# Gated cross-attention, then a shared and top-two routed expert feed-forward layer

A Trainium2 kernel in raw Bass, and a series of changes to it. Each change is traced through the code, then its result is given.

Eight batches first go through layer norm and cross-attention, software-pipelined across the engines by `over_batches`; most fp32 matmul operands are split into a rounded HI part, copied on the Scalar engine, and a LO remainder, subtracted on the Vector engine or Pool. A feed-forward stage then runs 31 tiles of 256 rows: eight through the shared expert, then 23 through routed experts, whose numbers are read from `etab`. Routing is computed during the first shared tiles: the Vector engine picks two experts per token, Pool builds slot numbers, and Pool scatters rows by indirect DMA into `xg`. Buffers made with `sb_attn` give their bytes to later tensors, among them `raw`, which holds the expert weights. All ordering between engines and DMAs is by explicit semaphores.

## The inputs

The reference program's inputs, by name, type and shape:

~~~text
x: float32 [8, 256, 256]
ctx_768: float32 [8, 120, 192]
g_xattn: float32 [1]
g_ffn: float32 [1]
L0_xattn_Wq: float32 [256, 512]
L0_xattn_Wk: float32 [192, 512]
L0_xattn_Wv: float32 [192, 512]
L0_xattn_Wout: float32 [512, 256]
L0_xattn_bout: float32 [256]
L0_ffn_gate_w: float32 [256, 8]
L0_ffn_w_gate: float32 [8, 256, 512]
L0_ffn_w_up: float32 [8, 256, 512]
L0_ffn_w_down: float32 [8, 512, 256]
L0_ffn_ws_gate: float32 [256, 512]
L0_ffn_ws_up: float32 [256, 512]
L0_ffn_ws_down: float32 [512, 256]
~~~

## The kernel

This version passes the check below. Parts that the changes do not touch are left out, as marked.

~~~python
from contextlib import ExitStack
import concourse.bass as bass
from concourse import mybir
F32 = mybir.dt.float32
F32R = mybir.dt.float32r
U32 = mybir.dt.uint32
I32 = mybir.dt.int32
ALU = mybir.AluOpType
ACT = mybir.ActivationFunctionType
AX = mybir.AxisListType
P = 128
HEADS = 8
DH = 64
PAIRS = HEADS // 2
EPS = 1e-5
HI, LO = 0, 1
PASSES = ((HI, HI), (HI, LO), (LO, HI))
def build(nc, x, ctx_in, g_xattn, g_ffn, wq, wk, wv, wo, bout, gate_w, w_gate, w_up, w_down,
          ws_gate, ws_up, ws_down, out):
    B, S, H = x.shape
    _, M, C = ctx_in.shape
    INNER = HEADS * DH
    KT = H // P
    CT = 2
    CP = C // CT
    QT = S // P
    MT = INNER // P
    T = B * QT
    SCALE = DH ** -0.5
    N = B * S
    E, _, D = w_gate.shape
    KD = D // P
    TOP = 2
    R = QT * P
    SHARED = N // R
    ROUTED = N * TOP // R + E - 1
    TILES = SHARED + ROUTED
    SLOT_STEPS = 2 + 2 * 4
    LAST_PAIR = TILES // 2 * 2 - 2
    CUTS = SHARED - 2
    RW = H + 2
    IDC, WC = H, H + 1
    GW = 2 * KT * D
    RAW = GW + KD * H
    EARLY = 7
    xg = nc.dram_tensor("xg", (ROUTED * R, RW), F32, kind="Internal").ap()
    es = ExitStack()
    early = ExitStack()
    with es:
        def sb(name, shape, dt=F32):
            return es.enter_context(nc.sbuf_tensor(name, shape, dt))
        def sb_attn(name, shape, dt=F32):
            return early.enter_context(nc.sbuf_tensor(name, shape, dt))
        def sem(name):
            return es.enter_context(nc.semaphore(name))
        psum = es.enter_context(nc.psum_tensor("psum", [P, 8, 512], F32))
        SCORES = [psum[:, 0:2], psum[:, 2:4]]
        TURNED = [psum[:, 6:8], psum[:, 4:6]]
        BA0, BA1, BB0, BB1, BC0, BC1, BD, BE = (psum[:, n] for n in range(8))
        GATE, UP = [psum[:, 0], psum[:, 2]], [psum[:, 1], psum[:, 3]]
        YB, TXB = [psum[:, 4, 0:H], psum[:, 5, 0:H]], psum[:, 6]
        ident = sb("ident", [P, P])
        half = sb("half", [P, QT])
        gx = sb("gx", [P, 2])
        tg = sb("tg", [P, 2])
        xr = [sb(f"xr{k}", [P, T, RW]) for k in range(TOP)]
        xn2 = sb("xn2", [P, QT, H])
        x2T = sb("x2T", [P, 2, KT, S], F32R)
# ... lines 69 to 78 left out
        more = sb("more", [P, E, E])
        count_i = sb("count_i", [P, ROUTED], I32)
        count = sb("count", [P, ROUTED])
        count_r = sb("count_r", [P, E])
        etab = sb("etab", [1, ROUTED + 2], I32)
        pos = sb("pos", [P, TOP, T], U32)
        pad = sb("pad", [P, QT, RW])
        wstage = sb_attn("wstage", [P, 4, 1024])
# ... lines 87 to 107 left out
        pT = sb_attn("pT", [M, 2, HEADS, S], F32R)
        oT = sb_attn("oT", [P, 2, PAIRS, S], F32R)
        rows = sb_attn("rows", [P, T, H])
        early.close()
        wgu = [sb(f"wgu{h}", [P, 2, 2 * KT, D // 2], F32R) for h in range(2)]
        wdn = [sb(f"wdn{h}", [P, 2, KD // 2, H], F32R) for h in range(2)]
        xin = sb("xin", [P, 2, QT, RW])
        tx = [sb(f"tx{n}", [P, 2, KT, R], F32R) for n in range(2)]
        meta = sb("meta", [P, 2, QT, 2])
        hid = sb("hid", [P, 2, 2 * R])
        hs = [sb(f"hs{h}", [P, 2, KD // 2, R], F32R) for h in range(2)]
        ys = sb("ys", [P, 2, QT, H])
        small = [sb_attn(f"small{n}", [P, T]) for n in range(6)]
        score = sb_attn("score", [P, T, E])
        shift = sb_attn("shift", [P, T, E])
        sel = [sb_attn(f"sel{k}", [P, T, E]) for k in range(TOP)]
        mask = sb_attn("mask", [P, T, E])
        inside = sb_attn("inside", [P, T, E])
        total = sb_attn("total", [P, T, E])
        cum = [sb_attn(f"cum{n}", [P, T, E]) for n in range(2)]
        slot = sb_attn("slot", [P, T, E])
        picked = [sb_attn(f"picked{k}", [P, T, E]) for k in range(TOP)]
        tokens_e = sb_attn("tokens_e", [P, E])
        square = sb_attn("square", [P, E, E])
        square2 = sb_attn("square2", [P, E, E])
# ... lines 133 to 150 left out
        whi_ready = sem("whi_ready")
        wlo_ready = sem("wlo_ready")
        stat_step = sem("stat_step")
        stat_ready = sem("stat_ready")
# ... lines 155 to 182 left out
        s_added = sem("s_added")
        pad_ready, id_ready = sem("pad_ready"), sem("id_ready")
        s_gw, gw_hi, gw_lo = sem("s_gw"), sem("gw_hi"), sem("gw_lo")
        stat2_step, stat2_ready, stat2_passed = sem("stat2_step"), sem("stat2_ready"), sem("stat2_passed")
        var2_passed, rstd2_step, rstd2_ready = sem("var2_passed"), sem("rstd2_step"), sem("rstd2_ready")
        xn2_ready, row0_ready, row1_ready = sem("xn2_ready"), sem("row0_ready"), sem("row1_ready")
        x2_done, x2_hi, x2_lo = sem("x2_done"), sem("x2_hi"), sem("x2_lo")
        l_done, l_ready = sem("l_done"), sem("l_ready")
        route_step = sem("route_step")
        shifted, expd = sem("shifted"), sem("expd")
        mask_ready, prefix_done = sem("mask_ready"), sem("prefix_done")
        counts_ready, slot_step = sem("counts_ready"), sem("slot_step")
        pos_ready, etab_ready = sem("pos_ready"), sem("etab_ready")
        tx_done, tx_hi, tx_lo = sem("tx_done"), sem("tx_hi"), sem("tx_lo")
        gu_done, silu_ready, h_ready = sem("gu_done"), sem("silu_ready"), sem("h_ready")
        h_hi, h_lo = sem("h_hi"), sem("h_lo")
        d_done, y_ready = sem("d_done"), sem("y_ready")
        w_hi = [sem(f"w_hi{g}") for g in range(4)]
        w_lo = [sem(f"w_lo{g}") for g in range(4)]
        meta_ready, pool_passed = sem("meta_ready"), sem("pool_passed")
        def f32(ap):
            return ap.bitcast(F32)
        def flat(ap):
            return ap.rearrange("p a b -> p (a b)")
        def group_raw(e, g):
            w = raw[:, bass.ds(e, 1)].squeeze(1)
            if g < 2:
                return w[:, 0:GW].rearrange("p (a n) -> p a n", n=D)[:, :, g * (D // 2):(g + 1) * (D // 2)]
            n = KD // 2 * H
            return w[:, GW + (g - 2) * n:GW + (g - 1) * n].rearrange("p (a n) -> p a n", n=H)
        def group_split(g, part):
            return (wgu[g] if g < 2 else wdn[g - 2])[:, part]
        def expert(eng, t):
            return eng.value_load(etab[0:1, bass.ds(t - SHARED, 1)], min_val=0, max_val=E - 1)
        def over_tiles(eng, step, routed_from_here=None):
            def peeled(t):
                step(t, t % 2, lambda d: t + d >= SHARED)
# ... lines 220 to 229 left out
        def over_routed(eng, step):
            with eng.Fori(SHARED // 2, LAST_PAIR // 2) as u:
                for p in range(2):
                    step(u * 2 + p, p, lambda d: True)
            for t in range(LAST_PAIR, TILES):
                step(t, t % 2, lambda d: True)
        def cuts(t, routed):
            return t - CUTS if routed else 1
        def has(n):
            return not isinstance(n, int) or 0 <= n < B
        def is_last(b):
            return isinstance(b, int) and b == B
        def over_batches(eng, step, before_last=None):
            step(0)
            step(1)
            with eng.Fori(2, B - 2) as b:
                step(b)
            for b in range(B - 2, B + 1):
                if b == B and before_last:
                    before_last()
                step(b)
        def exists(t):
            return not isinstance(t, int) or t < TILES
        block = es.enter_context(nc.Block())
        @block.sync
        def _(sp):
            def load_expert(sp, e):
                gate, up, down = (w_gate[e], w_up[e], w_down[e]) if e < E else (ws_gate, ws_up, ws_down)
                for n, w in enumerate((gate, up)):
                    sp.dma_start(raw[:, e, n * KT * D:(n + 1) * KT * D].rearrange("p (k d) -> p k d", d=D),
                                 w.rearrange("(k p) d -> p k d", p=P)).then_inc(s_raw[e], 16)
                sp.dma_start(raw[:, e, GW:RAW].rearrange("p (m h) -> p m h", h=H),
                             down.rearrange("(m p) h -> p m h", p=P)).then_inc(s_raw[e], 16)
            x_rows = x.rearrange("b (j p) h -> p (b j) h", p=P)
            sp.dma_start(rows[:, 0:QT], x_rows[:, 0:QT]).then_inc(s_x0, 16)
            def load_matrix(n, w, k):
                part = w.shape[0] // k
                sp.dma_start(wstage[0:part, n].rearrange("p (k n) -> p k n", k=k),
                             w.rearrange("(k p) n -> p k n", k=k)).then_inc(s_w[n], 16)
# ... lines 269 to 281 left out
            def store_rows(b):
                sp.wait_ge(y_added, b + 1)
                sp.dma_start(out[bass.ds(b * S, S)].rearrange("(j p) h -> p j h", p=P),
                             rows[:, bass.ds(b * QT, QT)]).then_inc(s_rows, 16)
            def shared_rows(t):
                sp.dma_start(xin[:, t % 2, :, 0:H], xr[0][:, t * QT:(t + 1) * QT, 0:H]).then_inc(x_loaded[t % 2], 16)
            def residual(t):
                sp.dma_start(ys[:, t % 2], out[t * R:(t + 1) * R].rearrange("(j q) h -> q j h", q=P)) \
                    .then_inc(s_res[t % 2], 16)
            def slot_rows(start, p):
                sp.dma_start(xin[:, p], xg[bass.ds(start, R)].rearrange("(j q) c -> q j c", q=P)) \
                    .then_inc(x_loaded[p], 16)
# ... lines 294 to 303 left out
            later = {0: (6, 5), 1: (4,), 2: (3,), 3: (2,), 4: (1,), 5: (0,)}
            for t in range(SHARED):
                sp.wait_ge(tx_done, t + 1)
                if t + 2 < SHARED:
                    shared_rows(t + 2)
                if t + 1 < SHARED:
                    if t >= 1:
                        sp.wait_ge(s_stored[(t + 1) % 2], 16 * ((t + 1) // 2))
                    residual(t + 1)
                for e in later.get(t, ()):
                    if e == 1:
                        sp.wait_ge(etab_ready, 1)
                    load_expert(sp, e)
                if t == SHARED - 2:
                    sp.wait_ge(s_slots, 16 * TOP * T)
                    slot_rows(0, 0)
                    sp.wait_ge(tx_done, SHARED)
                    slot_rows(R, 1)
                sp.wait_ge(y_ready, t + 1)
                sp.dma_start(out[t * R:(t + 1) * R].rearrange("(j q) h -> q j h", q=P), ys[:, t % 2]) \
                    .then_inc(s_stored[t % 2], 16)
            def refill(t, p, routed):
                if exists(t + 2):
                    start = t * R + (2 * R - N)
                    if not isinstance(t, int):
                        start = sp.snap(start)
                    sp.wait_ge(tx_done, t + 1)
# ... lines 331 to 334 left out
            sp.wait_ge(s_added, 16 * QT * ROUTED)
        @block.gpsimd
        def _(pool):
            nc.gpsimd.memset(ident[:], 0.0).then_inc(const_ready, 1)
            nc.gpsimd.memset(half[:], -0.5).then_inc(const_ready, 1)
            pool.wait_ge(const_ready, 2)
            nc.gpsimd.affine_select(out=ident[:], in_=ident[:], compare_op=ALU.not_equal, fill=1.0,
                                    base=0, pattern=[[-1, P]], channel_multiplier=1).then_inc(ident_ready, 1)
            pool.dma_start(gx[:, 0:1], g_xattn.partition_broadcast(P)).then_inc(s_g, 16)
            pool.dma_start(gx[:, 1:2], g_ffn.partition_broadcast(P)).then_inc(s_g, 16)
            pool.dma_start(bias[:], bout.partition_broadcast(P)).then_inc(s_b, 16)
            def context(n):
                pool.wait_ge(cT_done, n)
                nc.gpsimd.tensor_copy(cbuf[:], crow[:, bass.ds(n, 1)].squeeze(1)).then_inc(ctx_ready, 1)
            def prepare(n):
                pool.wait_ge(stat_ready, n + 1)
                pool.sem_inc(var_passed, 1)
                nc.gpsimd.tensor_scalar(vare[:], mv[:, :, 1], EPS, None, ALU.add).then_inc(rstd_step, 1)
                pool.wait_ge(rstd_step, n + 1)
                nc.gpsimd.tensor_tensor(rstd[:], vare[:], half[:], ALU.pow).then_inc(rstd_ready, 1)
            def prepare2(n):
                pool.wait_ge(stat2_ready, n + 1)
                pool.sem_inc(pool_passed, 1)
                nc.gpsimd.tensor_scalar(vare2[:], mv2[:, :, 1], EPS, None, ALU.add).then_inc(rstd2_step, 1)
                pool.wait_ge(rstd2_step, n + 1)
                nc.gpsimd.tensor_tensor(rstd2[:], vare2[:], half[:], ALU.pow).then_inc(rstd2_ready, 1)
            def keep_rows(n):
                pool.wait_ge(xn2_ready, n + 1)
                nc.gpsimd.tensor_copy(xr[1][:, bass.ds(n * QT, QT), 0:H], xn2[:]).then_inc(row1_ready, 1)
            def normalise(b, j):
                pool.wait_ge(rden_ready, QT * b + j + 1)
                nc.gpsimd.tensor_tensor(prob[:, j], prob[:, j], rden[:, j].unsqueeze(2).to_broadcast([P, HEADS, M]),
                                        ALU.mult).then_inc(norm_ready, 1)
            def add_bias(b):
                pool.wait_ge(xn_ready, b + 1)
                r = rows[:, bass.ds(b * QT, QT)]
                nc.gpsimd.tensor_tensor(r, r, bias[:].unsqueeze(1).to_broadcast([P, QT, H]),
                                        ALU.add).then_inc(biased, 1)
            def step(b):
                if has(b - 2):
# ... lines 375 to 386 left out
            prepare(0)
            nc.gpsimd.memset(f32(kz[:]), 0.0).then_inc(zero_ready, 1)
            pool.wait_ge(s_c, 16)
            context(0)
            nc.gpsimd.memset(f32(vz[:]), 0.0).then_inc(zero_ready, 1)
            nc.gpsimd.memset(pad[:], 0.0).then_inc(pad_ready, 1)
            pool.wait_ge(pad_ready, 1)
            nc.gpsimd.iota(pad[:, :, IDC].bitcast(I32), pattern=[[P, QT]], base=N, channel_multiplier=1) \
                .then_inc(pad_ready, 1)
            for k in range(TOP):
                nc.gpsimd.iota(xr[k][:, :, IDC].bitcast(I32), pattern=[[P, T]], base=0, channel_multiplier=1) \
                    .then_inc(id_ready, 1)
            nc.gpsimd.memset(ones[:], 1.0).then_inc(const_ready, 1)
            for t in (more, before):
                nc.gpsimd.memset(t[:], 1.0).then_inc(const_ready, 1)
            nc.gpsimd.iota(count_i[:], pattern=[[1, ROUTED]], base=0, channel_multiplier=0).then_inc(const_ready, 1)
            pool.wait_ge(const_ready, 6)
            nc.gpsimd.affine_select(out=more[:], in_=more[:], compare_op=ALU.is_gt, fill=0.0, base=0,
                                    pattern=[[-1, E], [1, E]], channel_multiplier=0).then_inc(const_ready, 1)
            nc.gpsimd.affine_select(out=before[:], in_=before[:], compare_op=ALU.is_gt, fill=0.0, base=0,
                                    pattern=[[1, P]], channel_multiplier=-1).then_inc(const_ready, 1)
            prepare(1)
            pool.wait_ge(s_b, 16)
            pool.wait_ge(tanh_ready, 1)
            nc.gpsimd.tensor_scalar(bias[:], bias[:], tg[:, 0:1], None, ALU.mult).then_inc(bias_ready, 1)
            pool.wait_ge(bias_ready, 1)
            over_batches(pool, step)
            split_low_shared = [group_raw(E, g) for g in range(4)]
            for g in (1, 2):
                pool.wait_ge(w_hi[g], 1)
                nc.gpsimd.tensor_tensor(group_split(g, LO), split_low_shared[g], f32(group_split(g, HI)),
                                        ALU.subtract).then_inc(w_lo[g], 1)
            prepare2(B - 1)
            keep_rows(B - 1)
            slot_steps = 0
            src = total
            pool.wait_ge(counts_ready, 1)
            for n, d in enumerate((1, 2, 4, 8)):
                dst = cum[n % 2]
                nc.gpsimd.tensor_copy(dst[:, 0:d], src[:, 0:d]).then_inc(slot_step, 1)
                nc.gpsimd.tensor_tensor(dst[:, d:T], src[:, d:T], src[:, 0:T - d], ALU.add).then_inc(slot_step, 1)
                slot_steps += 2
                pool.wait_ge(slot_step, slot_steps)
                src = dst
            nc.gpsimd.tensor_tensor(slot[:], src[:], total[:], ALU.subtract).then_inc(slot_step, 1)
            pool.wait_ge(slot_step, slot_steps + 1)
            nc.gpsimd.tensor_tensor(slot[:], slot[:], inside[:], ALU.add).then_inc(slot_step, 1)
            pool.wait_ge(id_ready, TOP)
            pool.wait_ge(row0_ready, B)
            pool.wait_ge(row1_ready, B)
            pool.wait_ge(pos_ready, 1)
            pool.wait_ge(s_pad, 16 * ROUTED)
            for j in range(T):
                for k in range(TOP):
                    pool.indirect_dma_start(out=xg, out_offset=bass.IndirectOffsetOnAxis(ap=pos[:, k, j:j + 1], axis=0),
                                            in_=xr[k][:, j, :], in_offset=None).then_inc(s_slots, 16)
            def split_low(number, g, e):
                pool.wait_ge(w_hi[g], number)
                nc.gpsimd.tensor_tensor(group_split(g, LO), group_raw(e, g), f32(group_split(g, HI)),
                                        ALU.subtract).then_inc(w_lo[g], 1)
            def copy_meta(t, p):
                pool.wait_ge(x_loaded[p], (t // 2 + 1) * 16 if isinstance(t, int) else t * 8 + (16 - 8 * p))
                pool.sem_inc(pool_passed, 1)
                nc.gpsimd.tensor_copy(meta[:, p], xin[:, p, :, IDC:RW]).then_inc(meta_ready, 1)
            def tile(t, p, routed):
                if exists(t + 1):
                    e1 = expert(pool, t + 1)
                    split_low(cuts(t + 1, True), 1, e1)
                    split_low(cuts(t + 1, True), 2, e1)
                if isinstance(t, int) or routed(-1):
                    pool.wait_ge(s_added, t * (16 * QT) - 16 * QT * SHARED)
                    pool.sem_inc(pool_passed, 1)
                if exists(t + 1):
                    copy_meta(t + 1, 1 - p)
                pool.wait_ge(y_ready, t + 1)
                pool.sem_inc(pool_passed, 1)
                for j in range(QT):
                    pool.indirect_dma_start(
                        out=out, out_offset=bass.IndirectOffsetOnAxis(ap=meta[:, p, j, 0:1].bitcast(U32), axis=0),
                        in_=ys[:, p, j], in_offset=None, compute_op=ALU.add).then_inc(s_added, 16)
            pool.wait_ge(etab_ready, 1)
            for e in range(E):
# ... lines 469 to 484 left out
        def _(act):
            def matrix_high(n):
                w, part = ((wq_s, P), (wk_s, CP), (wv_s, CP), (wo_s, P))[n]
                act.wait_ge(s_w[n], 16)
                nc.scalar.copy(w[:, HI].rearrange("p k n -> p (k n)"), wstage[0:part, n]).then_inc(whi_ready, 1)
            def transposed(n):
                act.wait_ge(xT_done, n + 1)
                nc.scalar.copy(xT[:, HI].rearrange("p k s -> p (k s)"), BC1).then_inc(xT_hi, 1)
            def transposed_context(n):
                act.wait_ge(cT_done, n + 1)
                nc.scalar.copy(cT[:, HI].rearrange("p k s -> p (k s)"), BC1[0:CP, 0:CT * M]).then_inc(cT_hi, 1)
            def projected(n):
                for i, bank in enumerate((BA0, BA1)):
                    act.wait_ge(q_done, 2 * n + i + 1)
                    nc.scalar.mul(qT[:, HI, 2 * i:2 * i + 2].rearrange("p k s -> p (k s)"), bank, SCALE) \
                        .then_inc(q_hi, 1)
# ... lines 501 to 514 left out
            def values(b):
                act.wait_ge(v_done, b + 1)
                act.wait_ge(zero_ready, 2)
                v = vz[:, HI].rearrange("p (g a) (c d) -> p g (a c) d", a=2, c=2)[:, :, 0:4:3]
                nc.scalar.copy(v, BE[0:M].rearrange("p (g a d) -> p g a d", g=PAIRS, a=2)).then_inc(v_hi, 1)
            def turned(b):
                for i in range(2):
                    act.wait_ge(p_done, 2 * b + i + 1)
                    nc.scalar.copy(pT[:, HI, 4 * i:4 * i + 4].rearrange("p (c h) s -> p c (h s)", c=2),
                                   TURNED[i][0:M]).then_inc(p_hi, 1)
            def attended(b, i):
                act.wait_ge(o_done, 2 * b + i + 1)
                nc.scalar.copy(oT[:, HI, 2 * i:2 * i + 2].rearrange("p k s -> p (k s)"), (BD, BC0)[i]).then_inc(o_hi, 1)
            def normed(n):
                act.wait_ge(xn2_ready, n + 1)
                nc.scalar.copy(xr[0][:, bass.ds(n * QT, QT), 0:H], xn2[:]).then_inc(row0_ready, 1)
                act.wait_ge(x2_done, n + 1)
                nc.scalar.copy(flat(x2T[:, HI]), BC0).then_inc(x2_hi, 1)
            def split_high(t, g, e):
                nc.scalar.copy(group_split(g, HI), group_raw(e, g)).then_inc(w_hi[g], 1)
            def rows_high(t, p):
                act.wait_ge(tx_done, t + 1)
                nc.scalar.copy(flat(tx[p][:, HI]), TXB).then_inc(tx_hi, 1)
# ... lines 538 to 560 left out
            def shared_high():
                act.wait_ge(s_raw[E], 48)
                for g in range(4):
                    split_high(0, g, E)
# ... lines 565 to 568 left out
            act.wait_ge(s_g, 32)
            nc.scalar.activation(tg[:], gx[:], ACT.Tanh).then_inc(tanh_ready, 1)
            projected(0)
            matrix_high(2)
# ... lines 573 to 577 left out
            def silu(t, h):
                act.wait_ge(gu_done, t * 2 + h + 1)
                nc.scalar.activation(hid[:, h], GATE[h], ACT.Silu).then_inc(silu_ready, 1)
            def hidden_high(t, h):
                act.wait_ge(h_ready, t * 2 + h + 1)
                nc.scalar.copy(flat(hs[h][:, HI]), hid[:, h]).then_inc(h_hi, 1)
# ... lines 584 to 588 left out
            def tile(t, p, routed):
                e1 = expert(act, t + 1) if exists(t + 1) and routed(1) else None
                e2 = expert(act, t + 2) if exists(t + 2) and routed(2) else None
                late = isinstance(t, int) and t == SHARED - 1
                if exists(t + 1) and not late:
                    rows_high(t + 1, 1 - p)
                begun = isinstance(t, int) and t == 0
                if begun:
                    act.wait_ge(shifted, 1)
                    nc.scalar.activation(score[:], shift[:], ACT.Exp).then_inc(expd, 1)
                else:
                    silu(t, 1)
                if isinstance(t, int) and t == 1:
                    act.wait_ge(prefix_done, 1)
                    nc.scalar.copy(flat(inside[:]), BE[:, 0:T * E])
                    nc.scalar.copy(flat(total[:]), BE[:, T * E:2 * T * E]).then_inc(counts_ready, 1)
                if e1 is not None:
                    split_high(t + 1, 1, e1)
                if not begun:
                    hidden_high(t, 1)
                if e1 is not None:
                    act.wait_ge(d_done, t * 2 + 1)
                    split_high(t + 1, 2, e1)
                if late:
                    rows_high(t + 1, 1 - p)
                if exists(t + 1):
                    silu(t + 1, 0)
                    if e2 is not None:
                        split_high(t + 2, 0, e2)
                    hidden_high(t + 1, 0)
                if e1 is not None:
                    act.wait_ge(d_done, t * 2 + 2)
                    split_high(t + 1, 3, e1)
            def all_weights():
                act.wait_ge(etab_ready, 1)
                for e in range(E):
                    act.wait_ge(s_raw[e], 48)
            over_tiles(act, tile, all_weights)
        @block.vector
        def _(dve):
            def low(dst, src, hi, done):
                nc.vector.tensor_tensor(dst, src, hi, ALU.subtract).then_inc(done, 1)
            def matrix_low(n):
                w, part = ((wq_s, P), (wk_s, CP), (wv_s, CP), (wo_s, P))[n]
                dve.wait_ge(whi_ready, n + 1)
                low(flat(w[:, LO]), wstage[0:part, n], flat(f32(w[:, HI])), wlo_ready)
# ... lines 635 to 650 left out
            def transposed(n):
                dve.wait_ge(xT_hi, n + 1)
                low(flat(xT[:, LO]), BC1, flat(f32(xT[:, HI])), xT_lo)
            def transposed_context(n):
                dve.wait_ge(cT_hi, n + 1)
                low(flat(cT[:, LO]), BC1[0:CP, 0:CT * M], flat(f32(cT[:, HI])), cT_lo)
            def projected(n):
                for i, bank in enumerate((BA0, BA1)):
                    dve.wait_ge(q_hi, 2 * n + i + 1)
                    part = slice(2 * i, 2 * i + 2)
                    nc.vector.scalar_tensor_tensor(
                        out=flat(qT[:, LO, part]), in0=bank, scalar=SCALE, in1=flat(f32(qT[:, HI, part])),
                        op0=ALU.mult, op1=ALU.subtract).then_inc(q_lo, 1)
            def projected_keys(n):
                dve.wait_ge(k_hi, n + 1)
# ... lines 666 to 670 left out
            def maximum(b, j):
                dve.wait_ge(s_done, QT * b + j + 1)
                sc = SCORES[j][:, :, 0:4 * M].rearrange("p c (h k) -> p c h k", k=M)
                nc.vector.tensor_reduce(mx[:, j].rearrange("p (c h) -> p c h", c=2), sc, AX.X, ALU.max,
                                        negate=True).then_inc(max_ready, 1)
            def denominator(b, j):
                dve.wait_ge(exp_ready, QT * b + j + 1)
                nc.vector.reciprocal(rden[:, j], den[:, j]).then_inc(rden_ready, 1)
            def values(b):
                dve.wait_ge(v_hi, b + 1)
                v = [vz[:, w].rearrange("p (g a) (c d) -> p g (a c) d", a=2, c=2)[:, :, 0:4:3] for w in (HI, LO)]
                low(v[LO], BE[0:M].rearrange("p (g a d) -> p g a d", g=PAIRS, a=2), f32(v[HI]), v_lo)
            def turned(b):
                for i in range(2):
                    dve.wait_ge(p_hi, 2 * b + i + 1)
                    q = [pT[:, w, 4 * i:4 * i + 4].rearrange("p (c h) s -> p c (h s)", c=2) for w in (HI, LO)]
                    low(q[LO], TURNED[i][0:M], f32(q[HI]), p_lo)
            def attended(b):
                for i, bank in enumerate((BD, BC0)):
                    dve.wait_ge(o_hi, 2 * b + i + 1)
                    part = slice(2 * i, 2 * i + 2)
                    low(flat(oT[:, LO, part]), bank, flat(f32(oT[:, HI, part])), o_lo)
            def add(b):
                dve.wait_ge(y_done, b + 1)
                dve.wait_ge(biased, b + 1)
                r = flat(rows[:, bass.ds(b * QT, QT)])
                nc.vector.scalar_tensor_tensor(out=r, in0=BC1, scalar=tg[:, 0:1], in1=r, op0=ALU.mult,
                                               op1=ALU.add).then_inc(y_added, 1)
            def statistics2(n):
                dve.wait_ge(y_added, n + 1)
# ... lines 701 to 715 left out
            def normed(n):
                dve.wait_ge(x2_hi, n + 1)
                low(flat(x2T[:, LO]), BC0, flat(f32(x2T[:, HI])), x2_lo)
            def logits(n):
                dve.wait_ge(l_done, n + 1)
                nc.vector.tensor_copy(logit[:, bass.ds(n * QT, QT)], BC0[:, 0:QT * E].rearrange("p (j e) -> p j e", e=E)) \
                    .then_inc(l_ready, 1)
            def rows_low(t, p):
                dve.wait_ge(tx_hi, t + 1)
                low(flat(tx[p][:, LO]), TXB, flat(f32(tx[p][:, HI])), tx_lo)
            def split_low(number, g, e):
                dve.wait_ge(w_hi[g], number)
                low(group_split(g, LO), group_raw(e, g), f32(group_split(g, HI)), w_lo[g])
# ... lines 729 to 764 left out
            def shared_low():
                split_low(1, 0, E)
                split_low(1, 3, E)
# ... lines 768 to 784 left out
            def hidden(t, h):
                dve.wait_ge(silu_ready, t * 2 + h + 1)
                nc.vector.tensor_tensor(hid[:, h], hid[:, h], UP[h], ALU.mult).then_inc(h_ready, 1)
            def hidden_low(t, h):
                dve.wait_ge(h_hi, t * 2 + h + 1)
                low(flat(hs[h][:, LO]), hid[:, h], flat(f32(hs[h][:, HI])), h_lo)
            over_batches(dve, step, shared_low)
            layer_norm2(B - 1)
            hidden(0, 0)
            hidden_low(0, 0)
            normed(B - 1)
            hidden(0, 1)
            hidden_low(0, 1)
            logits(B - 1)
            steps = [0]
            def then(i):
                steps[0] += 1
                i.then_inc(route_step, 1)
                dve.wait_ge(route_step, steps[0])
            V = nc.vector
            s0, s1, s2, s3, s4, s5 = (t[:] for t in small)
            def over_e(ap):
                return ap.unsqueeze(2).to_broadcast([P, T, E])
            dve.wait_ge(l_ready, B)
            then(V.tensor_reduce(s0, logit[:], AX.X, ALU.max))
            V.tensor_tensor(shift[:], logit[:], over_e(s0), ALU.subtract).then_inc(shifted, 1)
            def best(k, src, top):
                then(V.tensor_reduce(top, src[:], AX.X, ALU.max))
                then(V.tensor_tensor(equal[:], src[:], over_e(top), ALU.is_equal))
                then(V.tensor_tensor(equal[:], equal[:], first[:].unsqueeze(1).to_broadcast([P, T, E]), ALU.mult))
                then(V.tensor_reduce(s5, equal[:], AX.X, ALU.max))
                then(V.tensor_tensor(sel[k][:], equal[:], over_e(s5), ALU.is_equal))
            def softmax_and_first_choice():
                dve.wait_ge(const_ready, 8)
                V.tensor_copy(count[:], count_i[:])
                dve.wait_ge(expd, 1)
                then(V.tensor_reduce(s1, score[:], AX.X, ALU.add))
                then(V.reciprocal(s2, s1))
                then(V.tensor_tensor(score[:], score[:], over_e(s2), ALU.mult))
                then(V.tensor_scalar(first[:], count[:, 0:E], -1.0, float(E), ALU.mult, ALU.add))
                V.tensor_scalar(count_r[:], count[:, 0:E], float(R), None, ALU.mult)
                best(0, score, s0)
            def second_choice():
                then(V.scalar_tensor_tensor(out=rest[:], in0=sel[0][:], scalar=-2.0, in1=score[:], op0=ALU.mult,
                                            op1=ALU.add))
                best(1, rest, s1)
                V.tensor_tensor(mask[:], sel[0][:], sel[1][:], ALU.add).then_inc(mask_ready, 1)
            def weights_and_bases():
                then(V.tensor_tensor(s2, s0, s1, ALU.add))
                then(V.tensor_scalar(s3, s2, 1e-20, None, ALU.add))
                then(V.reciprocal(s4, s3))
                then(V.tensor_scalar(s5, s4, tg[:, 1:2], None, ALU.mult))
                V.tensor_tensor(xr[0][:, :, WC], s0, s5, ALU.mult)
                then(V.tensor_tensor(xr[1][:, :, WC], s1, s5, ALU.mult))
                dve.wait_ge(counts_ready, 1)
                then(V.tensor_reduce(tokens_e[:], total[:].rearrange("p t e -> p e t"), AX.X, ALU.add))
                then(V.tensor_tensor(square[:], tokens_e[:].unsqueeze(2).to_broadcast([P, E, E]),
                                     count_r[:].unsqueeze(1).to_broadcast([P, E, E]), ALU.is_gt))
                then(V.tensor_reduce(tiles_e[:], square[:], AX.X, ALU.add))
                then(V.tensor_tensor(square2[:], more[:], tiles_e[:].unsqueeze(1).to_broadcast([P, E, E]), ALU.mult))
                then(V.tensor_reduce(base_e[:], square2[:], AX.X, ALU.add))
                then(V.tensor_scalar(tiles_e[:], base_e[:], float(R), None, ALU.mult))
            def slots():
                dve.wait_ge(slot_step, SLOT_STEPS)
                then(V.tensor_tensor(slot[:], slot[:], tiles_e[:].unsqueeze(1).to_broadcast([P, T, E]), ALU.add))
                for k in range(TOP):
                    i = V.tensor_tensor(picked[k][:], sel[k][:], slot[:], ALU.mult)
                then(i)
                for k in range(TOP):
                    i = V.tensor_reduce(small[k][:], picked[k][:], AX.X, ALU.add)
                then(i)
                V.tensor_copy(pos[:, 0], s0)
                V.tensor_copy(pos[:, 1], s1).then_inc(pos_ready, 1)
            def owners():
                then(V.tensor_tensor(owner[:], base_e[0:1].unsqueeze(1).to_broadcast([1, ROUTED, E]),
                                     count[0:1].unsqueeze(2).to_broadcast([1, ROUTED, E]), ALU.is_gt))
                then(V.tensor_reduce(owner_f[:], owner[:], AX.X, ALU.add))
                V.tensor_copy(etab[0:1, 0:ROUTED], owner_f[:]).then_inc(etab_ready, 1)
            pieces = (softmax_and_first_choice, second_choice, weights_and_bases, slots, owners)
            def weigh_shared(t):
                dve.wait_ge(d_done, t * 2 + 2)
                dve.wait_ge(s_res[t % 2], 16 * (t // 2 + 1))
                for j in range(QT):
                    i = V.scalar_tensor_tensor(out=ys[:, t % 2, j], in0=YB[j], scalar=tg[:, 1:2], in1=ys[:, t % 2, j],
                                               op0=ALU.mult, op1=ALU.add)
                i.then_inc(y_ready, 1)
            def weigh(t, p, routed):
                dve.wait_ge(d_done, t * 2 + 2)
                dve.wait_ge(meta_ready, t - (SHARED - 1))
                if isinstance(t, int) and t - 2 < SHARED:
                    dve.wait_ge(s_stored[p], 16 * (SHARED // 2))
                else:
                    dve.wait_ge(s_added, t * (16 * QT) - 16 * QT * (SHARED + 1))
                for j in range(QT):
                    i = V.tensor_scalar(ys[:, p, j], YB[j], meta[:, p, j, 1:2], None, ALU.mult)
                i.then_inc(y_ready, 1)
            def tile(t, p, routed, between=None):
                e0 = expert(dve, t) if routed(0) else None
                e2 = expert(dve, t + 2) if exists(t + 2) and routed(2) else None
                late = isinstance(t, int) and t == SHARED - 1
                if exists(t + 1) and not late:
                    rows_low(t + 1, 1 - p)
                if e0 is not None:
                    split_low(cuts(t, True), 3, e0)
                if not isinstance(t, int) or t > 0:
                    hidden(t, 1)
                    hidden_low(t, 1)
                if between:
                    between()
                if late:
                    rows_low(t + 1, 1 - p)
                if exists(t + 1):
                    hidden(t + 1, 0)
                    if e2 is not None:
                        split_low(cuts(t + 2, True), 0, e2)
                    hidden_low(t + 1, 0)
                if e0 is not None:
                    weigh(t, p, routed)
                else:
                    weigh_shared(t)
            for t in range(SHARED):
                tile(t, t % 2, lambda d: t + d >= SHARED, pieces[2 * t] if 2 * t < len(pieces) else None)
                if 2 * t + 1 < len(pieces):
                    pieces[2 * t + 1]()
                if t == SHARED - 3:
                    dve.wait_ge(etab_ready, 1)
                    for e in range(E):
                        dve.wait_ge(s_raw[e], 48)
            tile(SHARED, 0, lambda d: d >= 0)
            tile(SHARED + 1, 1, lambda d: True)
            with dve.Fori(SHARED // 2 + 1, LAST_PAIR // 2) as u:
                for p in range(2):
                    tile(u * 2 + p, p, lambda d: True)
            for t in range(LAST_PAIR, TILES):
                tile(t, t % 2, lambda d: True)
        @block.tensor
        def _(pe):
# ... lines 922 to 944 left out
            def projections(n):
                pe.wait_ge(xT_lo, n + 1)
                if has(n - 1):
                    pe.wait_ge(exp_ready, QT * n - 1)
                pe.wait_ge(wlo_ready, 1)
                for h, bank in enumerate((BA0, BA1)):
                    for m in range(2):
# ... lines 952 to 955 left out
            def projected_keys(n):
                pe.wait_ge(cT_lo, n + 1)
                pe.wait_ge(wlo_ready, 2)
                if has(n - 1):
                    pe.wait_ge(exp_ready, QT * n)
# ... lines 961 to 973 left out
            def values(b):
                if has(b - 1):
                    pe.wait_ge(p_lo, 2 * b)
                pe.wait_ge(wlo_ready, 3)
                product(BE[0:M], lambda a, k: cT[:, a, k], lambda a, k: wv_s[:, a, k], range(CT)) \
                    .then_inc(v_done, 1)
# ... lines 980 to 1001 left out
            def project_out(b):
                pe.wait_ge(o_lo, 2 * b + 2)
                pe.wait_ge(wlo_ready, 4)
                for j in range(QT):
                    t = product(BC1[:, j * H:(j + 1) * H], lambda a, k: oT[:, a, k, j * P:(j + 1) * P],
                                lambda a, k: wo_s[:, a, k], range(MT))
                t.then_inc(y_done, 1)
# ... lines 1009 to 1035 left out
            def gate_up(t, p, h, routed):
                pe.wait_ge(w_lo[h], cuts(t, routed))
                pe.wait_ge(tx_lo, t + 1)
                if not isinstance(t, int) or t >= 1:
# ... lines 1040 to 1081 left out
            def count_prefixes():
                pe.wait_ge(mask_ready, 1)
                m = mask[:].rearrange("p t e -> p (t e)")
                nc.tensor.matmul(BE[:, 0:T * E], before[:], m, start=True, stop=True)
                nc.tensor.matmul(BE[:, T * E:2 * T * E], ones[:], m, start=True, stop=True).then_inc(prefix_done, 1)
            def down(t, h, routed):
                pe.wait_ge(w_lo[2 + h], cuts(t, routed))
                pe.wait_ge(h_lo, t * 2 + h + 1)
                if isinstance(t, int) and t == 0 and h == 0:
# ... lines 1091 to 1100 left out
            def tile(t, p, routed):
                late = isinstance(t, int) and t == SHARED - 1
                if exists(t + 1) and not late:
                    rows_in(t + 1, 1 - p)
                if not isinstance(t, int) or t > 0:
                    gate_up(t, p, 1, routed(0))
                down(t, 0, routed(0))
                if isinstance(t, int) and t == 1:
                    count_prefixes()
                if late:
                    rows_in(t + 1, 1 - p)
                if exists(t + 1):
                    gate_up(t + 1, 1 - p, 0, routed(1))
                down(t, 1, routed(0))
            over_tiles(pe, tile)
_INS = ['x', 'ctx_768', 'g_xattn', 'g_ffn', 'L0_xattn_Wq', 'L0_xattn_Wk', 'L0_xattn_Wv', 'L0_xattn_Wout',
        'L0_xattn_bout', 'L0_ffn_gate_w', 'L0_ffn_w_gate', 'L0_ffn_w_up', 'L0_ffn_w_down', 'L0_ffn_ws_gate',
        'L0_ffn_ws_up', 'L0_ffn_ws_down']
_OUT = (8, 256, 256)
_SPARE = 256
def kernel(**inputs):
# ... lines 1122 to 1127 left out
    for name in _INS:
        a = _np.ascontiguousarray(inputs[name])
        arrays[f"in_{name}_dram"] = a
        args.append(nc.dram_tensor(f"in_{name}_dram", a.shape, _mybir.dt.from_np(a.dtype), kind="ExternalInput").ap())
    out = nc.dram_tensor("out_dram", (_OUT[0] * _OUT[1] + _SPARE, _OUT[2]), _mybir.dt.float32, kind="ExternalOutput").ap()
# ... lines 1133 to 1136 left out
~~~

## The check

Each version is built for the chip and then run in the instruction-level simulator with its race detector on. The run must end, and the outputs must be finite and agree with the reference within bounds. A version can fail by a data race (a PSUM bank conflict among them), a semaphore race, a deadlock, NaN or inf, wrong values, a read of memory that it has not written, or a refusal by the build. The simulator fills memory that was never written with NaN and refuses most reads of bytes that still belong to an earlier tile.

## Change 1, to the kernel above

~~~diff
--- before.py
+++ after.py
@@ -895,13 +895,14 @@
                     rows_low(t + 1, 1 - p)
                 if exists(t + 1):
                     hidden(t + 1, 0)
-                    if e2 is not None:
-                        split_low(cuts(t + 2, True), 0, e2)
-                    hidden_low(t + 1, 0)
                 if e0 is not None:
                     weigh(t, p, routed)
                 else:
                     weigh_shared(t)
+                if exists(t + 1):
+                    hidden_low(t + 1, 0)
+                if e2 is not None:
+                    split_low(cuts(t + 2, True), 0, e2)
             for t in range(SHARED):
                 tile(t, t % 2, lambda d: t + d >= SHARED, pieces[2 * t] if 2 * t < len(pieces) else None)
                 if 2 * t + 1 < len(pieces):
~~~

In the Vector engine's `tile`, `hidden_low(t + 1, 0)` and the `split_low` of group 0 for tile `t + 2` now come after `weigh` or `weigh_shared`. Two things are to be checked: whether `d_done` can reach `t * 2 + 2` without either moved step, and whether `hid[:, 0]` and `raw` keep the values that the moved steps read until they have run.

In the tensor engine's `tile`, `gate_up(t + 1, 1 - p, 0, routed(1))` and `down(t, 1, routed(0))` come last. For a routed tile their printed waits are `w_lo[0]` at t - 5, `tx_lo` at t + 2, `w_lo[3]` at t - 6 and `h_lo` at `t * 2 + 2`. The Vector engine supplies the last three by `rows_low`, the group 3 `split_low` and `hidden_low(t, 1)`, all ahead of `weigh`. Count t - 5 of `w_lo[0]` belongs to tile t - 1; the moved split makes t - 4. The moved `hidden_low` makes `h_lo` 2t + 3, first asked for by `down(t + 1, 0)`. Neither moved step is needed.

`hid[:, 0]` is next written by `silu(t + 2, 0)`, which waits for `gu_done` at 2t + 5. The tensor engine issues that `gate_up` after `down(t + 1, 0)`, which waits for `h_lo` at 2t + 3, so the moved read has finished. Each slice of `raw` takes three loads, 48 counts; the Vector engine awaits 48 for all eight experts after tile 5, its first moved split runs in tile 6, and no printed load refills a slice.

Verdict: it passes the check.

Result: the version passed the check.

## Change 2, on top of change 1

~~~diff
--- before.py
+++ after.py
@@ -117,7 +117,8 @@
         hid = sb("hid", [P, 2, 2 * R])
         hs = [sb(f"hs{h}", [P, 2, KD // 2, R], F32R) for h in range(2)]
         ys = sb("ys", [P, 2, QT, H])
-        small = [sb_attn(f"small{n}", [P, T]) for n in range(6)]
+        small = [sb_attn(f"small{n}", [P, T]) for n in range(7)]
+        slot_f = [sb_attn(f"slot_f{k}", [P, T]) for k in range(TOP)]
         score = sb_attn("score", [P, T, E])
         shift = sb_attn("shift", [P, T, E])
         sel = [sb_attn(f"sel{k}", [P, T, E]) for k in range(TOP)]
@@ -192,6 +193,7 @@
         shifted, expd = sem("shifted"), sem("expd")
         mask_ready, prefix_done = sem("mask_ready"), sem("prefix_done")
         counts_ready, slot_step = sem("counts_ready"), sem("slot_step")
+        sum_ready, weight_ready = sem("sum_ready"), sem("weight_ready")
         pos_ready, etab_ready = sem("pos_ready"), sem("etab_ready")
         tx_done, tx_hi, tx_lo = sem("tx_done"), sem("tx_hi"), sem("tx_lo")
         gu_done, silu_ready, h_ready = sem("gu_done"), sem("silu_ready"), sem("h_ready")
@@ -313,6 +315,7 @@
                 for e in later.get(t, ()):
                     if e == 1:
                         sp.wait_ge(etab_ready, 1)
+                        sp.wait_ge(weight_ready, 3)
                     load_expert(sp, e)
                 if t == SHARED - 2:
                     sp.wait_ge(s_slots, 16 * TOP * T)
@@ -431,6 +434,13 @@
             nc.gpsimd.tensor_tensor(slot[:], src[:], total[:], ALU.subtract).then_inc(slot_step, 1)
             pool.wait_ge(slot_step, slot_steps + 1)
             nc.gpsimd.tensor_tensor(slot[:], slot[:], inside[:], ALU.add).then_inc(slot_step, 1)
+            top1, top2, part, scale = (small[n][:] for n in (0, 1, 4, 6))
+            pool.wait_ge(sum_ready, 1)
+            nc.gpsimd.tensor_scalar(scale, part, tg[:, 1:2], None, ALU.mult).then_inc(weight_ready, 1)
+            pool.wait_ge(weight_ready, 1)
+            nc.gpsimd.tensor_tensor(xr[0][:, :, WC], top1, scale, ALU.mult).then_inc(weight_ready, 1)
+            nc.gpsimd.tensor_tensor(xr[1][:, :, WC], top2, scale, ALU.mult).then_inc(weight_ready, 1)
+            pool.wait_ge(weight_ready, 3)
             pool.wait_ge(id_ready, TOP)
             pool.wait_ge(row0_ready, B)
             pool.wait_ge(row1_ready, B)
@@ -802,7 +812,7 @@
                 i.then_inc(route_step, 1)
                 dve.wait_ge(route_step, steps[0])
             V = nc.vector
-            s0, s1, s2, s3, s4, s5 = (t[:] for t in small)
+            s0, s1, s2, s3, s4, s5, _ = (t[:] for t in small)
             def over_e(ap):
                 return ap.unsqueeze(2).to_broadcast([P, T, E])
             dve.wait_ge(l_ready, B)
@@ -829,13 +839,10 @@
                                             op1=ALU.add))
                 best(1, rest, s1)
                 V.tensor_tensor(mask[:], sel[0][:], sel[1][:], ALU.add).then_inc(mask_ready, 1)
-            def weights_and_bases():
                 then(V.tensor_tensor(s2, s0, s1, ALU.add))
                 then(V.tensor_scalar(s3, s2, 1e-20, None, ALU.add))
-                then(V.reciprocal(s4, s3))
-                then(V.tensor_scalar(s5, s4, tg[:, 1:2], None, ALU.mult))
-                V.tensor_tensor(xr[0][:, :, WC], s0, s5, ALU.mult)
-                then(V.tensor_tensor(xr[1][:, :, WC], s1, s5, ALU.mult))
+                V.reciprocal(s4, s3).then_inc(sum_ready, 1)
+            def bases_and_slots():
                 dve.wait_ge(counts_ready, 1)
                 then(V.tensor_reduce(tokens_e[:], total[:].rearrange("p t e -> p e t"), AX.X, ALU.add))
                 then(V.tensor_tensor(square[:], tokens_e[:].unsqueeze(2).to_broadcast([P, E, E]),
@@ -844,23 +851,23 @@
                 then(V.tensor_tensor(square2[:], more[:], tiles_e[:].unsqueeze(1).to_broadcast([P, E, E]), ALU.mult))
                 then(V.tensor_reduce(base_e[:], square2[:], AX.X, ALU.add))
                 then(V.tensor_scalar(tiles_e[:], base_e[:], float(R), None, ALU.mult))
-            def slots():
                 dve.wait_ge(slot_step, SLOT_STEPS)
                 then(V.tensor_tensor(slot[:], slot[:], tiles_e[:].unsqueeze(1).to_broadcast([P, T, E]), ALU.add))
                 for k in range(TOP):
                     i = V.tensor_tensor(picked[k][:], sel[k][:], slot[:], ALU.mult)
                 then(i)
                 for k in range(TOP):
-                    i = V.tensor_reduce(small[k][:], picked[k][:], AX.X, ALU.add)
+                    i = V.tensor_reduce(slot_f[k][:], picked[k][:], AX.X, ALU.add)
                 then(i)
-                V.tensor_copy(pos[:, 0], s0)
-                V.tensor_copy(pos[:, 1], s1).then_inc(pos_ready, 1)
+                for k in range(TOP):
+                    i = V.tensor_copy(pos[:, k], slot_f[k][:])
+                i.then_inc(pos_ready, 1)
             def owners():
                 then(V.tensor_tensor(owner[:], base_e[0:1].unsqueeze(1).to_broadcast([1, ROUTED, E]),
                                      count[0:1].unsqueeze(2).to_broadcast([1, ROUTED, E]), ALU.is_gt))
                 then(V.tensor_reduce(owner_f[:], owner[:], AX.X, ALU.add))
                 V.tensor_copy(etab[0:1, 0:ROUTED], owner_f[:]).then_inc(etab_ready, 1)
-            pieces = (softmax_and_first_choice, second_choice, weights_and_bases, slots, owners)
+            pieces = (softmax_and_first_choice, second_choice, bases_and_slots, owners)
             def weigh_shared(t):
                 dve.wait_ge(d_done, t * 2 + 2)
                 dve.wait_ge(s_res[t % 2], 16 * (t // 2 + 1))
~~~

The routing-weight products move from the Vector engine to Pool, slot sums get their own `slot_f` buffers, and `bases_and_slots` merges two pieces. Two things are to be checked: whether every expert load into bytes shared with `small`, `slot_f` and the buffers placed after them follows their last access, and whether `slot_step` can reach `SLOT_STEPS` while the Vector engine waits inside tile 1.

`raw` gives each expert 3072 floats. By lines left out of the listing, the routing buffers open in slice 0; `small` through `square2` hold 112 + 32 + 1536 + 136 = 1816 floats, 48 more than in the version it starts from, so they end no later than slice 1. The sync engine waits for `etab_ready` 1 and `weight_ready` 3 before issuing expert 1, and issues expert 0 a tile later. On the Vector engine's strict-FIFO queue the `slot_f` copies precede `owners`, whose first two steps are awaited through `route_step` before the third raises `etab_ready`. Pool's slot sums are covered because the Vector engine awaited `slot_step`; its three products each add 1 to `weight_ready`. Every last access precedes the loads.

Pool adds 4 × 2 + 1 + 1 = 10 to `slot_step`, equal to `SLOT_STEPS`. It starts on `counts_ready`, which needs `prefix_done`, `mask_ready` and, through `down(1, 0)`, `h_lo` 3. `mask_ready` and that `h_lo` come before the Vector engine enters tile 1. Pool's `sum_ready` wait stands after the tenth slot instruction, so the count reaches 10.

Verdict: it passes the check.

Result: the version passed the check.

## Change 3, on top of change 2

~~~diff
--- before.py
+++ after.py
@@ -315,7 +315,6 @@
                 for e in later.get(t, ()):
                     if e == 1:
                         sp.wait_ge(etab_ready, 1)
-                        sp.wait_ge(weight_ready, 3)
                     load_expert(sp, e)
                 if t == SHARED - 2:
                     sp.wait_ge(s_slots, 16 * TOP * T)
~~~

The sync engine no longer waits for `weight_ready` to reach 3 before it loads expert 1, and keeps only the wait on `etab_ready`. Two things are to be checked: whether the remaining waits order Pool's three weight multiplies before the loads of experts 1 and 0 wherever bytes are shared, and whether `xr[k][:, :, WC]` is complete before the indirect DMAs read it.

Pool's three products stand after the tenth `slot_step` instruction, `slot[:]` plus `inside[:]`. They read `small` 0, 1 and 4, write `small` 6, and each raises `weight_ready`. `small` comes from `sb_attn`, and expert 0's slice of `raw` covers its bytes. `etab_ready` is raised at the end of `owners` on the Vector engine, whose only tie to this part of Pool is `dve.wait_ge(slot_step, SLOT_STEPS)`. That count of 10 is complete before the first product has run. `sum_ready` points the other way, from the Vector engine to Pool, and the `tx_done` and `y_ready` counts that the sync engine awaits before it loads expert 0 wait on no product.

`s_slots` does follow the products, but the sync engine awaits it at `t == SHARED - 2`, tile 6, and expert 0 is loaded at tile 5. The gate load of expert 0 may thus write over `small[0]` while the product into `xr[0][:, :, WC]` still reads it as `top1`. For the indirect DMAs, Pool keeps its own `pool.wait_ge(weight_ready, 3)`, so the `WC` columns are complete. The unordered load is a data race.

Verdict: it fails with a data race.

Result: the version failed with a data race.

~~~text
RaceCondition: Single-core race (core 0)
WRITE(raw) without proper synchronization with prior op READ(small0) which is Pool instruction #110, but this WRITE is only synchronized with Pool instructions through #108. The current op is SDMA packets on HWDGE queue of SP (qSPDynamicHW) engines 0,1,2,3,4,5,6,7,8,9,10,11,12,13,14,15 (#84 on engine 0).
Prior Instruction I-426 :  PL TensorTensor wait:S[weight_ready]>=1 out=[dt.float32@xr0_set+257:[[4128, 128], [258, 16]]] in=[dt.float32@small0_set:[[16, 128], [1, 16]], dt.float32@small6_set:[[16, 128], [1, 16]]] op=AluOpType.mult  update:S[weight_ready]++1
[cut]
~~~
